# A change to a kernel

A Trainium2 kernel in raw Bass. Each change is traced through the code before it is run; then its result is given, and at the end why.

## The inputs

From the reference program:

~~~python
kernel_name = 'mk_conv_seq_d2_conv_nchw64_d1e6c0'
~~~

The reference program's inputs, by name, type and shape:

~~~text
x: float32 [16, 64, 128, 128]
L0_conv_lpf: float32 [7]
L1_conv_fg_w1: float32 [16, 64]
L1_conv_fg_w2: float32 [64, 16]
L1_conv_q_w: float32 [64, 64]
L1_conv_q_b: float32 [64]
L1_conv_sr1_w: float32 [64, 64, 8, 8]
L1_conv_sr1_b: float32 [64]
L1_conv_ln1_g: float32 [64]
L1_conv_ln1_b: float32 [64]
L1_conv_kv1_w: float32 [64, 128]
L1_conv_kv1_b: float32 [128]
L1_conv_sr2_w: float32 [64, 64, 16, 16]
L1_conv_sr2_b: float32 [64]
L1_conv_ln2_g: float32 [64]
L1_conv_ln2_b: float32 [64]
L1_conv_kv2_w: float32 [64, 128]
L1_conv_kv2_b: float32 [128]
L1_conv_dw_w: float32 [64, 1, 3, 3]
L1_conv_proj_w: float32 [64, 64]
L1_conv_proj_b: float32 [64]
~~~

## The kernel

This version passes the check below. Parts that the changes do not touch are left out, as marked.

~~~python
from contextlib import ExitStack
import numpy as np
import concourse.bass as bass
from concourse import mybir
F32 = mybir.dt.float32
BF16 = mybir.dt.bfloat16
ALU = mybir.AluOpType
ACT = mybir.ActivationFunctionType
AX = mybir.AxisListType
B, C, S = 16, 64, 128
NPIX = S * S
HALF = NPIX // 2
RANK = NPIX // 2
KH = 65
STEPS = 26
WAITS = 4
AHEAD = 2
WEIGHS = (2, 4, 7)
# ... lines 19 to 27 stand in the diff
MID = 5
BIG = 2.0 ** 100
SMALL = {}
_off = 0
for _n, _w in (("ident", 128), ("pair", 128), ("ones64", 64), ("cdft", 128), ("sdft", 128), ("nsdft", 128),
               ("fdft", 128), ("edft", 128), ("halves", STEPS + 1), ("swap", 128),
               ("ut", 266), ("d0", 64), ("d1", 64), ("ur", 80), ("dbd", 96), ("dxr", 128), ("dbz", 96), ("bdm", 80), ("w1", 32), ("w2", 128), ("qw", 128), ("qb", 1),
               ("sr1b", 1), ("sr2b", 1), ("ln1g", 1), ("ln1b", 1), ("ln2g", 1), ("ln2b", 1),
               ("kv1w", 128), ("kv2w", 128), ("k1b", 1), ("v1b", 1), ("k2b", 1), ("v2b", 1),
               ("dw", 9), ("pw", 128), ("pb", 64)):
    SMALL[_n] = (_off, _w)
    _off += _w
NSMALL = _off
SIGNALS = (
    "up_ps t1 tm yw_ps yr dn_ps vt tr_ps vv vr z_ps zz xr ru_ps rt rw_ps ry rd_ps rb mw_ps my mb mv_ps mq mz_ps mzz zcl zst0 zst1 zst2 zst3 zad "
    "md_v md_p md_cv md_ca md_s md_r md_fs md_g md_lift md_raise md_ta md_tb md_got md_mm md_row md_end "
# ... lines 44 to 50 left out
def program(nc, xa, xb, lev, msel, xh, small, sr1w, sr2w, out, nb=B):
    ctx = ExitStack()
    with ctx:
# ... lines 54 to 56 left out
        R5 = sb("R5", [128, 2048])
        R6 = sb("R6", [128, 8192])
        R1 = sb("R1", [128, 10240])
        R2 = sb("R2", [128, 8448])
        Z = sb("Z", [128, C, S])
        R4 = sb("R4", [128, 8448])
        W = sb("Wk", [128, 3072])
        st = sb("st", [128, 80])
        sB = sb("sB", [128, C])
        ones = sb("ones", [64, 128])
        row = sb("row", [1, 128])
        selk = sb("selk", [64, 3, 4, 96], BF16)
        KST = sb("KST", [104, 4, 320], BF16)
        identb = sb("identb", [128, 128], BF16)
        pairb = sb("pairb", [128, 64], BF16)
        ps = ctx.enter_context(nc.psum_tensor("ps", [128, 8, 512], F32))
        def c(name, rows=128):
# ... lines 74 to 81 stand in the diff
        XH = [(R4, R2)[k // 4][:, o:o + 1024].rearrange("p (c w) -> p c w", c=8)
              for k, o in enumerate([0, 1024, 2048, 3072, 4352, 5376, 6400, 7424])]
        SP = R1[:, 0:2 * C * KH].rearrange("p (c s k) -> p c s k", c=C, s=2)
        MAG = R4[:, 0:66 * C].rearrange("p (k c) -> p k c", c=C)
        GATE = R4[:, 66 * C:132 * C].rearrange("p (c k) -> p c k", c=C)
        MAGT = R2[:, 0:33 * 128]
        HID = R2[:, 33 * 128:33 * 128 + 1152]
        XF = R2[:, 0:S * C].rearrange("p (w c) -> p w c", c=C)
        XFT = R4[:, 0:64 * S].rearrange("p (v h) -> p v h", h=S)
        PB = R1[:, :].rearrange("p (b k n) -> p b k n", b=2, k=10)
        T1 = [R1[:, 532 * i:532 * i + 532].rearrange("p (h c n) -> p h c n", h=2, c=2) for i in range(2)]
        Y = [R1[:, 1064 + 1024 * i:2088 + 1024 * i].rearrange("p (j n) -> p j n", j=2) for i in range(2)]
        VT = [R1[:, 3112 + 512 * i:3624 + 512 * i] for i in range(2)]
        V = [R1[:, 4136 + 1024 * i:5160 + 1024 * i].rearrange("p (h g n) -> p h g n", h=2, g=4) for i in range(2)]
        XR = R4[:, 4224:4320].rearrange("p (g w) -> p g w", w=6)
        T1R = R4[0:96, 4320:4581]
# ... lines 98 to 104 left out
        ZS = R1[:, 6184:8232].rearrange("p (g w) -> p g w", g=16)
# ... lines 106 to 118 left out
        TAP1 = R1[:, 0:2048].rearrange("p (t o) -> p t o", o=64)
        TAP2 = R1[:, 2048:10240].rearrange("p (t o) -> p t o", o=64)
        QH = [R5[:, 0:1024].bitcast(BF16), R4[:, 0:1024].bitcast(BF16)]
        QM = [R5[:, 1024:2048].bitcast(BF16), R4[:, 1024:2048].bitcast(BF16)]
# ... lines 123 to 134 left out
        (up_ps, t1, tm, yw_ps, yr, dn_ps, vt, tr_ps, vv, vr, z_ps, zz, xr, ru_ps, rt, rw_ps, ry, rd_ps, rb,
         mw_ps, my, mb, mv_ps, mq, mz_ps, mzz, zcl, zst0, zst1, zst2, zst3, zad,
         md_v, md_p, md_cv, md_ca, md_s, md_r, md_fs, md_g, md_lift, md_raise, md_ta, md_tb, md_got, md_mm, md_row, md_end,
# ... lines 138 to 147 left out
        NT = 4 * NU
        o9, _ = SMALL["dw"]
        segs = ((0, 256, "1", VP1, 16), (256, 320, "2", VP2, 8))
        lo, cnt, gg, hi = st[:, 0:1], st[:, 64:80], st[:, 9:10], st[:, 11:12]
        pm, other, hs = st[:, 12:14], st[:, 14:16], st[:, 16:16 + STEPS + 1]
        mm, mids, lift, uu = st[:, 52:60], st[:, 46:48], st[:, 48:49], st[:, 10:11]
        m1 = st[:, 50:54]
        def P0(n, rows=128):
            return ps[0:rows, 7, 496:496 + n]
        class Bank7:
            def __init__(self):
                self.reader, self.asked = None, 0
            def free(self, e):
                if self.reader:
                    e.wait_ge(*self.reader)
            def ask(self):
# ... lines 164 to 201 stand in the diff
            b7.reader = (md_r, STEPS + 1)
            b7.free(e)
            e.matmul(P0(1), lhsT=c("pair"), rhs=cnt[:, 0:1], start=True, stop=True).then_inc(md_p, 1)
            b7.ask()
            e.wait_ge(md_row, 1)
            b7.free(e)
            e.transpose(ps[0:1, 7, 384:512], pm[:, 0:1], c("ident")).then_inc(md_p, 1)
            b7.ask()
            yield
            e.wait_ge(md_row, 2)
            b7.free(e)
            e.matmul(P0(1, 64), lhsT=row[0:1, 0:64], rhs=ones[0:1, 0:1], start=True, stop=True).then_inc(md_p, 1)
            b7.ask()
            yield
            e.wait_ge(md_row, 3)
# ... lines 217 to 223 stand in the diff
                e.wait_ge(md_v, 2 + k)
                for i, (o1, o2) in enumerate(SIGNS):
                    if k or i:
# ... lines 227 to 242 stand in the diff
                    e.wait_ge(md_raise, k)
                e.tensor_scalar(lift, gg, FEWER, BIG, ALU.is_lt, ALU.mult).then_inc(md_lift, 1)
                e.wait_ge(md_lift, 2 * k + 1)
                e.tensor_tensor(lift, lift, mid, ALU.add).then_inc(md_lift, 1)
            for i in range(9):
                if i < 8:
                    e.wait_ge(md_ta, i + 1)
                    if i > 1:
                        e.wait_ge(md_mm, i - 1)
                    e.tensor_tensor(TF[i % 2], MF[i % 2], xc[:, 1024 * i:1024 * i + 1024], ALU.add).then_inc(md_tb, 1)
                yield
                if i > 0:
                    yield
            yield
            yield
        def dve_median(e, halves):
            for k in range(4):
                if halves[k // 2] is not None and k % 2 == 0:
# ... lines 261 to 267 stand in the diff
            e.wait_ge(md_p, 1)
            e.tensor_copy(other[:, 0:1], P0(1)).then_inc(md_g, 1)
            e.wait_ge(md_g, 1)
            e.tensor_tensor(hi, other[:, 0:1], pm[:, 0:1], ALU.max).then_inc(md_got, 1)
            e.wait_ge(md_got, 5)
            e.tensor_scalar(hs, c("halves"), hi, None, ALU.mult).then_inc(md_v, 1)
            for k in range(STEPS):
                mid, then = mids[:, k % 2:k % 2 + 1], mids[:, (k + 1) % 2:(k + 1) % 2 + 1]
                e.wait_ge(md_v, 2 + k)
                for i, (o0, o1) in enumerate(MASKS):
                    e.tensor_scalar(MK[i], xc[:, o0:o1], mid, 2.0, ALU.is_le, ALU.mult).then_inc(md_cv, 1)
# ... lines 279 to 288 stand in the diff
                    e.wait_ge(md_g, 2 + k)
                    e.tensor_scalar(uu, gg, FEWER, hs[:, k + 1:k + 2], ALU.is_lt, ALU.mult).then_inc(md_got, 1)
                    e.wait_ge(md_got, 6 + k)
                    e.scalar_tensor_tensor(then, uu, hs[:, k + 2:k + 3], mid, ALU.subtract, ALU.add).then_inc(md_v, 1)
            e.wait_ge(md_lift, 2 * STEPS)
            e.tensor_tensor(hi, hi, lift, ALU.min).then_inc(md_v, 1)
            e.wait_ge(md_v, STEPS + 2)
            for i in range(9):
                if i < 8:
                    if i > 1:
                        e.wait_ge(md_tb, i - 1)
                        e.wait_ge(md_fs, i - 1)
                    e.tensor_scalar(MF[i % 2], xc[:, 1024 * i:1024 * i + 1024], hi, BIG, ALU.is_le, ALU.mult).then_inc(md_ta, 1)
                yield
                if i > 0:
                    e.wait_ge(md_tb, i)
                    e.tensor_reduce(mm[:, i - 1:i], TF[(i - 1) % 2], axis=AX.X, op=ALU.min).then_inc(md_mm, 1)
                    yield
            e.wait_ge(md_fs, 8)
            e.tensor_reduce(cnt[:, 0:1], ps[:, 7, 336:464], axis=AX.X, op=ALU.add).then_inc(md_r, 1)
            e.wait_ge(md_mm, 8)
            e.tensor_reduce(pm[:, 0:1], mm, axis=AX.X, op=ALU.min).then_inc(md_row, 1)
# ... lines 311 to 316 left out
            yield
# ... lines 318 to 320 left out
            e.tensor_scalar(gg[0:64], gg[0:64], -0.5, 0.5, ALU.mult, ALU.add).then_inc(md_got, 1)
# ... lines 322 to 324 left out
            e.tensor_tensor(q, v2, hi[0:64], ALU.add).then_inc(md_got, 1)
# ... lines 326 to 329 left out
            yield
# ... lines 331 to 339 left out
        def add_median(e, k):
            e.tensor_tensor(XH[k], XH[k], sB[:, 8 * k:8 * k + 8].unsqueeze(2).to_broadcast([128, 8, 128]), ALU.add)
# ... lines 342 to 356 left out
        def tensor(e):
            b7 = Bank7()
            med = pe_median(e, b7)
            def slot(n):
                for _ in range(n):
                    next(med, None)
            def rest_up(b):
                e.wait_ge(xr, b + 1)
                b7.free(e)
                e.matmul(ps[0:96, 7, 0:261], lhsT=XR.rearrange("p g w -> p (g w)"), rhs=ut[:, 0:261],
                         start=True, stop=True).then_inc(ru_ps, 1)
                b7.reader = (rt, b + 1)
            def rest_across(b):
                b7.free(e)
                e.wait_ge(rt, b + 1)
                e.matmul(ps[0:80, 7, 0:261], lhsT=c("ur", 96), rhs=T1R, start=True, stop=True).then_inc(rw_ps, 1)
                b7.reader = (ry, b + 1)
            def rest_down(b):
                b7.free(e)
# ... lines 376 to 380 left out
                b7.reader = (rb, b + 1)
            def mid_up(b):
                b7.free(e)
# ... lines 384 to 388 left out
                b7.reader = (my, b + 1)
            def mid_across(b):
                b7.free(e)
# ... lines 392 to 397 left out
                b7.reader = (mq, b + 1)
            def mid_down(b):
                b7.free(e)
                e.wait_ge(mq, b + 1)
                e.matmul(ps[0:96, 7, 0:128], lhsT=c("dbz", 80), rhs=VM, start=True, stop=True).then_inc(mz_ps, 1)
                b7.reader = (mzz, b + 1)
            for n in range(P + 5):
                if n < P and n % 8 < 3:
                    (rest_up, rest_across, rest_down)[n % 8](n // 8)
                if n < P:
                    if n:
                        e.wait_ge(t1, n)
                    for i in range(2):
                        x = XH[n // 4][:, 2 * (n % 4) + i, :]
                        for j in range(2):
                            r = slice(64 * j, 64 * j + 64)
# ... lines 414 to 419 stand in the diff
                    if m:
                        e.wait_ge(yr, m)
                    for j in range(2):
                        r = slice(64 * j, 64 * j + 64)
                        op = e.matmul(ps[:, 2 + j, :].rearrange("p (c h n) -> p c h n", c=2, h=2),
                                      lhsT=ut[r, 133 * j:133 * j + 128],
                                      rhs=T1[m % 2][r].rearrange("p h c n -> p c h n")[:, :, :, 0:128], start=True, stop=True)
                    op.then_inc(yw_ps, 1)
                slot(1 if n > 1 else 0)
                m = n - 2
                if 0 <= m < P:
                    e.wait_ge(yr, m + 1)
                    if m:
                        e.wait_ge(vt, m)
                    for j in range(2):
                        op = e.matmul(ps[64 * j:64 * j + 64, 4, :], lhsT=c(f"d{j}"), rhs=Y[m % 2][:, j, :],
                                      start=True, stop=True)
                    op.then_inc(dn_ps, 1)
                m = n - 4
                if 0 <= m < P and m % 2:
                    gq = m // 2
                    e.wait_ge(vr, m + 1)
                    if gq:
                        e.wait_ge(zz, gq)
                    for j in range(2):
# ... lines 445 to 450 stand in the diff
                    if m:
                        e.wait_ge(vv, m)
                    for i in range(4):
                        op = e.transpose(ps[:, 5, 128 * i:128 * i + 128], VT[m % 2][:, 128 * i:128 * i + 128], c("ident"))
                    op.then_inc(tr_ps, 1)
                if n >= 8 and n % 8 < 3:
                    (mid_up, mid_across, mid_down)[n % 8](n // 8 - 1)
                slot(1 if n > 1 else 0)
            for n in range(17):
                slot(1)
                if n < 16:
                    k = n % 2
                    e.wait_ge(zz, n + 1)
                    e.wait_ge(zad, n + 1)
                    if n > 1:
                        e.wait_ge(s1, n - 1)
                    else:
                        e.wait_ge(t1, P)
                        e.wait_ge(yr, P)
                    for i in range(4):
# ... lines 471 to 476 stand in the diff
                    pr = ps[:, 2 + k, 0:260].rearrange("p (g k) -> p g k", g=4)
                    pi = ps[:, 4 + k, 0:260].rearrange("p (g k) -> p g k", g=4)
                    e.wait_ge(s1, m + 1)
                    if m > 1:
                        e.wait_ge(sq, m - 1)
                        e.wait_ge(im, m - 1)
                    else:
                        e.wait_ge(vt, P)
                        e.wait_ge(vv, P)
                    e.matmul(pr, lhsT=c("cdft"), rhs=S1[k][:, :, 0, :], start=True, stop=False)
# ... lines 487 to 492 stand in the diff
                k, np_ = grp % 2, 4 if grp < 8 else 1
                if grp > 1:
                    e.wait_ge(mgt, grp - 1)
                else:
                    e.wait_ge(im, 16)
                for i in range(np_):
# ... lines 499 to 504 stand in the diff
                if grp == 0:
                    e.wait_ge(s1, 16)
                if grp == 8:
                    e.wait_ge(gelu, 1)
                op = e.matmul(ps[32 * g4:32 * g4 + 32, k, 0:w], lhsT=c("w1"), rhs=MAGT[:, 512 * grp:512 * grp + w],
                              start=True, stop=True)
                if g4 == 3 or grp == 8:
                    op.then_inc(h_ps, 1)
                slot(1)
            for grp in range(9):
                k, np_ = grp % 2, 4 if grp < 8 else 1
                e.wait_ge(gelu, grp // 4 + 1)
                if grp > 1:
                    e.wait_ge(sig, grp - 1)
                else:
                    e.wait_ge(sq, 16)
                for i in range(np_):
                    op = e.matmul(
                        ps[:, 2 + k, 128 * i:128 * i + 128],
# ... lines 524 to 529 stand in the diff
                    k = m % 2
                    e.wait_ge(av, m + 1)
                    if m > 1:
                        e.wait_ge(rr, m - 1)
                    else:
                        e.wait_ge(gelu, 3)
                    for i in range(4):
                        even, odd = (ps[64 * j:64 * j + 64, k, 128 * i:128 * i + 128] for j in range(2))
                        e.matmul(even, lhsT=GG[k][:, i, 0, 0:64], rhs=c("cdft"), start=True, stop=False)
                        e.matmul(odd, lhsT=GG[k][:, i, 1, 1:65], rhs=c("cdft"), start=True, stop=False)
                        e.matmul(even, lhsT=GG[k][:, i, 1, 0:64], rhs=c("nsdft"), start=False, stop=True)
                        op = e.matmul(odd, lhsT=GG[k][:, i, 0, 1:65], rhs=c("sdft"), start=False, stop=True)
                    op.then_inc(inv_ps, 1)
                m = n - 2
                if 0 <= m:
                    k = m % 2
                    e.wait_ge(rr, m + 1)
                    if m > 1:
                        e.wait_ge(xf, m - 1)
# ... lines 549 to 555 stand in the diff
            for grp in range(16):
                k = grp % 4
                if grp > 3:
                    if k % 2:
                        e.wait_ge(xfa, grp // 4 * 2 - 1 + k // 2)
                    else:
                        e.wait_ge(xfd, grp // 4 * 2 - 1 + k // 2)
                elif k == 2:
                    e.wait_ge(mgt, 9)
                elif k == 3:
                    e.wait_ge(md_end, 1)
                for i in range(4):
                    v = 4 * grp + i
                    op = e.transpose(ps[:, 4 + k, 128 * i:128 * i + 128], XF[:, 2 * v:2 * v + 2, :].rearrange("p w c -> p (w c)"),
                                     c("ident"))
                op.then_inc(xt_ps, 1)
            b6, b7 = [(xfd, 8)], [(xfa, 8)]
            def stage(g, j, bk):
                v0 = 16 * g + 4 * j
                bank = b7 if bk == 7 else b6
# ... lines 576 to 610 left out
            for half in range(2):
                for i, (s0, s1_, n, vp, w) in enumerate(segs):
                    o, _ = SMALL[f"kv{n}w"]
# ... lines 614 to 659 left out
            def values():
# ... lines 661 to 664 left out
                b7[0] = (vx, 1)
            def weigh(t, i):
                k = t % 2
                if i == 0:
# ... lines 669 to 671 left out
                    e.wait_ge(*b7[0])
# ... lines 673 to 676 left out
                if i == 2:
                    op.then_inc(pv_ps, 1)
                    b7[0] = (ou, t + 1)
# ... lines 680 to 713 left out
                        maxima(ahead // 4, ahead % 4, w)
                    if w == 1 and t and t + AHEAD - 1 < NT:
                        lay_max(t + AHEAD - 1)
                    if w in WEIGHS and prev:
                        weigh(t - 1, WEIGHS.index(w))
                    if w == 4 and done2:
                        turn_back(t - 2)
                    if w == 6 and done2:
                        project_out(t - 2)
                    if w == 9 and prev:
                        denominators(t - 1)
                    if (t, w) in STAGES:
                        stage(*STAGES[t, w])
        def vector(e):
            med = dve_median(e, [None, in_xc[1]])
            def slot(n):
# ... lines 730 to 735 stand in the diff
                    if b:
                        e.wait_ge(rw_ps, b)
                    e.tensor_copy(T1R, ps[0:96, 7, 0:261]).then_inc(rt, 1)
                if n < P and n % 8 == 2:
                    b = n // 8
                    e.wait_ge(rd_ps, b + 1)
# ... lines 742 to 754 stand in the diff
                    e.wait_ge(z_ps, gq + 1)
# ... lines 756 to 761 stand in the diff
                    e.wait_ge(tr_ps, m + 1)
                    if gq > 1:
                        e.wait_ge(z_ps, gq - 1)
                    e.tensor_copy(V[gq % 2][:, :, o:o + 2, :],
                                  ps[:, 5, :].rearrange("p (c h n) -> p h c n", c=2, h=2)).then_inc(vv, 1)
                if n >= 8 and n % 8 == 1:
                    b = n // 8 - 1
                    e.wait_ge(mv_ps, b + 1)
                    if b:
                        e.wait_ge(mz_ps, b)
                    e.tensor_copy(VM, ps[0:80, 7, 0:128]).then_inc(mq, 1)
                slot(1 if n > 1 else 0)
            for i in range(2):
                e.memset(S1[i][:, :, 0, 64:65], 0.0)
            for n in range(17):
                slot(1)
                if n < 16:
                    k = n % 2
                    e.wait_ge(f_ps, n + 1)
                    if n > 1:
                        e.wait_ge(im_ps, n - 1)
# ... lines 783 to 793 stand in the diff
                e.wait_ge(mt_ps, grp + 1)
# ... lines 795 to 801 stand in the diff
                    k, s4 = n % 2, slice(4 * n, 4 * n + 4)
                    if n == 0:
                        e.wait_ge(sig, 9)
                        e.wait_ge(mag, 16)
                        e.wait_ge(im, 16)
                    if n > 1:
                        e.wait_ge(inv_ps, n - 1)
                    e.tensor_tensor(GG[k], SP[:, s4, :, :], GATE[:, s4, 0:65].unsqueeze(2).to_broadcast([128, 4, 2, 65]),
# ... lines 810 to 816 stand in the diff
                                    ALU.add).then_inc(xf, 1)
            for _ in med:
                pass
            for grp in range(0, 16, 2):
                e.wait_ge(xt_ps, grp + 1)
                if grp == 0:
                    e.wait_ge(av, 16)
                e.tensor_copy(XFT[:, 4 * grp:4 * grp + 4, :],
                              ps[:, 4 + grp % 4, :].rearrange("p (v h) -> p v h", h=S)).then_inc(xfd, 1)
            def stage(g, j, bk):
                o = 512 * j
                e.wait_ge(qh, 4 * g + j + 1)
                if 4 * g + j > 1:
                    e.wait_ge(ql, 4 * g + j - 1)
                e.scalar_tensor_tensor(RS[j % 2], ps[:, bk, :], c("qb"), QH[g == 2][:, o:o + 512],
                                       ALU.add, ALU.subtract).then_inc(qr, 1)
            for j in range(4):
# ... lines 834 to 837 left out
                e.tensor_tensor(zj, zj, c("pb").unsqueeze(2).to_broadcast([128, C, 32]), ALU.add).then_inc(zb, 1)
# ... lines 839 to 843 left out
            e.tensor_scalar(XS[:, 0:256], ps[0:64, 2, 0:256], c("sr1b", 64), None, ALU.add)
            e.tensor_scalar(XS[:, 256:320], ps[0:64, 2, 256:320], c("sr2b", 64), None, ALU.add).then_inc(kd, 1)
# ... lines 846 to 850 left out
            e.tensor_scalar(XQ[:, :], ps[0:64, 1, 0:320], 1e-5, None, ALU.add).then_inc(kd, 1)
# ... lines 852 to 856 left out
            for s0, s1_, n, vp, w in segs:
                op = e.tensor_scalar(XN[:, s0:s1_], XN[:, s0:s1_], c(f"ln{n}g", 64), c(f"ln{n}b", 64), ALU.mult, ALU.add)
            op.then_inc(kd, 1)
            for i, (s0, s1_, n, vp, w) in enumerate(segs):
                e.wait_ge(kp, 4 + i)
                op = e.tensor_scalar(KK[:, s0:s1_], ps[0:64, 4 * i, s0:s1_], c(f"k{n}b", 64), 0.25, ALU.add, ALU.mult)
# ... lines 863 to 871 left out
            def maxima(u, s4, i):
                g, h0, blk_, bq = 32 * u + 8 * s4 + i, 2 * (i % 2), i // 2, i % 2
                e.wait_ge(mx_ps, g + 1)
                e.tensor_reduce(MX[(4 * u + s4) % 2][:, blk_, h0:h0 + 2], ps[:, 2 + 2 * bq:4 + 2 * bq, 0:320],
                                axis=AX.X, op=ALU.max).then_inc(mx, 1)
# ... lines 877 to 909 left out
            def project_out(t):
# ... lines 911 to 916 left out
                e.tensor_tensor(zo_, ps[:, 6, 0:256].rearrange("p (w c) -> p c w", w=4), zo_, ALU.add).then_inc(zo, 1)
# ... lines 918 to 937 left out
        def scalar(e):
            med = act_median(e)
            def slot(n):
                for _ in range(n):
                    next(med, None)
            for n in range(P + 5):
                if n < P and n % 8 == 1:
                    b = n // 8
                    e.wait_ge(rw_ps, b + 1)
                    if b:
                        e.wait_ge(rd_ps, b)
                        e.wait_ge(mb, b)
                    e.activation(YR, ps[0:80, 7, 0:261], ACT.Relu, scale=4.0).then_inc(ry, 1)
                if n < P:
                    e.wait_ge(up_ps, n + 1)
                    if n > 1:
# ... lines 954 to 960 stand in the diff
                    if m > 1:
                        e.wait_ge(dn_ps, m - 1)
                    e.activation(Y[m % 2], ps[:, 2:4, :], ACT.Relu, scale=4.0).then_inc(yr, 1)
                if n >= 8 and n % 8 == 0:
                    b = n // 8 - 1
                    e.wait_ge(mw_ps, b + 1)
                    if b:
                        e.wait_ge(mv_ps, b)
                    e.activation(YM.rearrange("p j n -> p (j n)"), ps[:, 7, 0:160], ACT.Relu, scale=4.0).then_inc(my, 1)
                if n >= 8 and n % 8 == 2:
                    b = n // 8 - 1
                    e.wait_ge(mz_ps, b + 1)
# ... lines 973 to 981 stand in the diff
                    e.wait_ge(re_ps, m + 1)
                    if m == 0:
                        e.wait_ge(tm, P)
                    e.activation(SP[:, 4 * m:4 * m + 4, 0, :], pr, ACT.Copy)
# ... lines 986 to 996 stand in the diff
                    rows, o = 128 if grp < 8 else 32, 512 * (grp // 4)
                    e.wait_ge(h_ps, grp // 4 + 1)
                    e.activation(HID[0:rows, o:o + w], ps[0:rows, k, 0:w], ACT.Gelu).then_inc(gelu, 1)
                slot(1)
            for grp in range(9):
                np_ = 4 if grp < 8 else 1
# ... lines 1003 to 1008 stand in the diff
                    e.wait_ge(inv_ps, m + 1)
                    if m > 1:
# ... lines 1011 to 1017 stand in the diff
                e.wait_ge(xt_ps, grp + 1)
                if grp == 1:
                    e.wait_ge(av, 16)
                e.activation(XFT[:, 4 * grp:4 * grp + 4, :], ps[:, 4 + grp % 4, :].rearrange("p (v h) -> p v h", h=S),
                             ACT.Copy).then_inc(xfa, 1)
            def stage(g, j, bk):
                o = 512 * j
                e.wait_ge(q_ps, 4 * g + j + 1)
                if j == 0:
                    free_levels(e, g)
                e.activation(QH[g == 2][:, o:o + 512], ps[:, bk, :], ACT.Identity, bias=c("qb")).then_inc(qh, 1)
            for j in range(4):
                stage(0, j, 6)
            e.wait_ge(c1_ps, 1)
            e.wait_ge(xt_ps, 16)
            e.activation(XP[:, 0:256], ps[:, 0, 0:256], ACT.Copy).then_inc(ka, 1)
# ... lines 1034 to 1074 left out
        def gpsimd(e):
            med = pool_median(e)
            def slot(n):
                for _ in range(n):
                    next(med, None)
            def gather(b):
                if b:
                    e.wait_ge(ru_ps, b)
                for i in range(2):
                    op = e.tensor_copy(XR[:, 8 * i:8 * i + 8, :], XH[2 * b + i][:, :, 61:67])
                op.then_inc(xr, 1)
            e.memset(ZS, 0.0).then_inc(zcl, 1)
            gather(0)
            for n in range(P + 5):
                if n < P:
                    b, o = n // 8, 2 * (n % 8)
                    e.wait_ge(t1, n + 1)
                    if b > 1 and o == 0:
                        e.wait_ge(mw_ps, b - 1)
                    e.tensor_tensor(T1M[b % 2][:, o:o + 2, :], T1[n % 2][:, 0, :, 128:133], T1[n % 2][:, 1, :, 128:133],
# ... lines 1095 to 1101 stand in the diff
                    if b:
                        e.wait_ge(mv_ps, b)
                    e.tensor_tensor(BD, c("bdm", 80).rearrange("p (g y) -> p g y", y=MID),
                                    YR[:, 128:133].unsqueeze(1).to_broadcast([80, 16, MID]), ALU.mult).then_inc(mb, 1)
                m = n - 3
                if 0 <= m < P:
                    gq, o, b = m // 2, 2 * (m % 2), m // 8
                    e.wait_ge(vv, m + 1)
                    e.wait_ge(rb, b + 1)
                    part = V[gq % 2][:, :, o:o + 2, 61:67]
                    e.tensor_tensor(part, part, RB[b % 2][:, :, 2 * (m % 8):2 * (m % 8) + 2, :], ALU.add).then_inc(vr, 1)
                if n >= 12 and n % 8 > 3:
                    b, i = n // 8 - 1, n % 8 - 4
                    e.wait_ge(zst[b], 96)
                    e.wait_ge(zz, 4 * b + 4)
# ... lines 1117 to 1125 stand in the diff
                    e.wait_ge(im, m + 1)
                    e.tensor_tensor(SQI[k], SP[:, 4 * m:4 * m + 4, 1, :], SP[:, 4 * m:4 * m + 4, 1, :], ALU.mult).then_inc(sqi, 1)
                    e.wait_ge(sqi, m + 1)
                    e.wait_ge(sq, m + 1)
# ... lines 1130 to 1139 stand in the diff
                o = 512 * j
                mid, low = QM[g == 2][:, o:o + 512], QL[g == 2][:, o:o + 512]
                e.wait_ge(qr, 4 * g + j + 1)
                if j == 0:
                    free_levels(e, g)
                e.tensor_copy(mid, RS[j % 2]).then_inc(qm, 1)
                e.wait_ge(qm, 4 * g + j + 1)
                e.tensor_tensor(low, RS[j % 2], mid, ALU.subtract).then_inc(ql, 1)
            for j in range(4):
                stage(0, j, 6)
            steps = 0
            e.wait_ge(ka, 4)
            for i, (s0, s1_, n, vp, w) in enumerate(segs):
                dst = (VS[:, 0:256] if n == "1" else VS[:, 256:320]).rearrange("p (a b) -> p a b", a=w)
                for t9 in range(9):
                    dx, dy = t9 // 3, t9 % 3
# ... lines 1156 to 1159 left out
                    if t9:
                        e.wait_ge(kg, steps)
                        e.tensor_tensor(dst, dst, part, ALU.add).then_inc(kg, 1)
# ... lines 1163 to 1224 left out
        def first_tensor(e):
            e.wait_ge(in_c, 16)
            e.wait_ge(vm, 1)
            for _ in pe_median(e, Bank7()):
                pass
        def first_vector(e):
# ... lines 1231 to 1236 left out
            e.tensor_copy(pairb[:, :], c("pair")[:, 0:64])
            e.memset(ones[:, :], 1.0).then_inc(vm, 1)
            e.memset(st[:, 60:61], 0.0).then_inc(stored, 16)
            for _ in dve_median(e, in_xc):
                pass
        def first_scalar(e):
            e.wait_ge(in_xc[0], 32)
            e.wait_ge(in_xc[1], 32)
            for _ in act_median(e):
                pass
        def first_gpsimd(e):
            e.wait_ge(in_xc[0], 32)
            e.wait_ge(in_xc[1], 32)
            for _ in pool_median(e):
# ... lines 1251 to 1376 left out
~~~

## The check

Each version is built for the chip and then run in the instruction-level simulator with its race detector on. The run must end, and the outputs must be finite and agree with the reference within bounds. A version can fail by a data race, a semaphore race, a deadlock, NaN or inf, wrong values, a read of memory that it has not written, or a refusal by the build. The simulator fills memory that was never written with NaN and refuses most reads of bytes that still belong to an earlier tile. The race detector takes semaphore waits and drains, with what follows from them, as order. Queue order serves between TensorE's matmuls and transposes, except in the row-tile case below; on another engine it does not order a compute instruction's write after an earlier compute instruction's read, whatever the distance. It also counts as data races, when nothing orders them, two engines on one PSUM bank and 32-partition quadrant, reads included; two matmuls from different row tiles of one tiling mode into one bank and quadrant; and two Pool instructions in which different Q7 cores both read or both write the same 16 partitions, the cores being counted from each operand's start partition. A wait on an engine's compute instruction covers its earlier compute instructions. Most reads of SBUF or PSUM bytes last written under another tensor's name are refused, padding included.

## Change 1, to the kernel above

~~~diff
--- before.py
+++ after.py
@@ -19,9 +19,9 @@
 STAGES = {(0, 2): (1, 0, 6), (0, 6): (1, 1, 6), (1, 4): (1, 2, 6), (1, 9): (1, 3, 7),
           **{(8 * g - 12 + j, 9): (g, j, 7) for g in (2, 3) for j in range(4)}}
 LOADS = {u: 2 if u == 2 else 4 * u - 8 for u in range(2, 8)}
-MASKS = ((0, 2560), (4096, 6656))
-SIGNS = ((2560, 4096), (6656, 8192))
-SUM = 160
+SUM = 116
+MASKS = ((0, 22 * SUM), (4096, 4096 + 22 * SUM))
+SIGNS = ((22 * SUM, 4096), (4096 + 22 * SUM, 8192))
 SIGNED = sum(b - a for a, b in SIGNS)
 FEWER = 2.0 * (RANK - SIGNED)
 P = C // 2
@@ -74,8 +74,8 @@
             o, w = SMALL[name]
             return cst[0:rows, o:o + w]
         xc = R6[:, :]
-        MK = [R5[:, 0:1280].bitcast(BF16), R1[:, 8320:9600].bitcast(BF16)]
-        junka = R5[:, 1280:2048].bitcast(BF16)
+        MK = [R5[:, 0:11 * SUM].bitcast(BF16), R1[:, 8320:8320 + 11 * SUM].bitcast(BF16)]
+        junka = R5[:, 11 * SUM:2048].bitcast(BF16)
         MF = [R5[:, 512 * i:512 * i + 512].bitcast(BF16) for i in range(2)]
         TF = [R5[:, 1024:2048], R1[:, 8320:9344]]
         dg = R5[0:64, 0:64]
@@ -164,38 +164,44 @@
                 self.asked += 1
                 self.reader = (md_g, self.asked)
         def pe_median(e, b7):
-            def sums(mask, width, first, last):
+            def sums(mask, at, width, first=True, last=True):
                 n = mask.shape[1] // (2 * width)
                 for q in range(n):
                     for j in range(2):
                         o = width * (2 * q + j)
-                        op = e.matmul(ps[64 * j:64 * j + 64, 7, 336:336 + width], lhsT=pairb[:, :], rhs=mask[:, o:o + width],
+                        op = e.matmul(ps[64 * j:64 * j + 64, 7, at:at + width], lhsT=pairb[:, :], rhs=mask[:, o:o + width],
                                       start=first and q == 0, stop=last and q == n - 1)
                 return op
-            for _ in range(4):
+            for _ in range(8):
                 yield
             e.wait_ge(md_v, 1)
             b7.free(e)
             e.matmul(P0(1), lhsT=c("swap"), rhs=pm[:, 0:1], start=True, stop=True).then_inc(md_p, 1)
             b7.ask()
             for k in range(STEPS):
-                yield
-                yield
+                for _ in range(3):
+                    yield
+                e.wait_ge(md_cv, 2 * k + 1)
+                b7.free(e)
+                sums(MK[0], 264, SUM)
+                for _ in range(2):
+                    yield
                 e.wait_ge(md_cv, 2 * k + 2)
                 b7.free(e)
-                sums(MK[0], SUM, True, False)
-                sums(MK[1], SUM, False, True).then_inc(md_s, 1)
+                sums(MK[1], 264 + SUM, SUM).then_inc(md_s, 1)
                 b7.reader = (md_r, k + 1)
-                yield
+                for _ in range(2):
+                    yield
                 e.wait_ge(md_ca, 2 * k + 2)
                 b7.free(e)
                 e.matmul(P0(3), lhsT=c("pair"), rhs=cnt[:, 0:3], start=True, stop=True).then_inc(md_p, 1)
                 b7.ask()
+                yield
             for i in range(9):
                 if i < 8:
                     e.wait_ge(md_ta, i + 1)
                     b7.free(e)
-                    sums(MF[i % 2], 128, i == 0, i == 7).then_inc(md_fs, 1)
+                    sums(MF[i % 2], 336, 128, i == 0, i == 7).then_inc(md_fs, 1)
                 yield
                 if i > 0:
                     yield
@@ -217,7 +223,7 @@
             b7.free(e)
             e.matmul(ps[:, 7, 448:512], lhsT=ones[:, :], rhs=dg, start=True, stop=True).then_inc(md_p, 1)
         def act_median(e):
-            for _ in range(4):
+            for _ in range(8):
                 yield
             for k in range(STEPS):
                 mid = mids[:, k % 2:k % 2 + 1]
@@ -227,16 +233,16 @@
                         e.wait_ge(md_ca, 2 * k + i)
                     e.activation(junka[:, 0:o2 - o1], xc[:, o1:o2], ACT.Sign, bias=mid, scale=-1.0,
                                  accum_out=cnt[:, 1 + i:2 + i]).then_inc(md_ca, 1)
-                    yield
-                yield
+                    for _ in range(4):
+                        yield
             for _ in range(17 + 2):
                 yield
         def pool_median(e):
-            for _ in range(4):
+            for _ in range(8):
                 yield
             for k in range(STEPS):
                 mid = mids[:, k % 2:k % 2 + 1]
-                for i in range(3):
+                for _ in range(8):
                     yield
                 e.wait_ge(md_g, 2 + k)
                 if k:
@@ -261,7 +267,8 @@
                     e.wait_ge(halves[k // 2], 32)
                 e.tensor_reduce(m1[:, k:k + 1], xc[:, 2048 * k:2048 * k + 2048], axis=AX.X, op=ALU.max,
                                 apply_absolute_value=True).then_inc(md_got, 1)
-                yield
+                for _ in range(2):
+                    yield
             e.wait_ge(md_got, 4)
             e.tensor_reduce(pm[:, 0:1], m1, axis=AX.X, op=ALU.max).then_inc(md_v, 1)
             e.memset(mids[:, 0:1], 0.0)
@@ -279,10 +286,12 @@
                     if i == 0 and k:
                         e.wait_ge(md_lift, 2 * k)
                         e.tensor_tensor(hi, hi, lift, ALU.min).then_inc(md_raise, 1)
+                    for _ in range(2 + 2 * i):
+                        yield
+                e.wait_ge(md_s, k + 1)
+                e.tensor_reduce(cnt[:, 0:1], ps[:, 7, 264:264 + 2 * SUM], axis=AX.X, op=ALU.add).then_inc(md_r, 1)
+                for _ in range(2):
                     yield
-                e.wait_ge(md_s, k + 1)
-                e.tensor_reduce(cnt[:, 0:1], ps[:, 7, 336:336 + SUM], axis=AX.X, op=ALU.add).then_inc(md_r, 1)
-                yield
                 e.wait_ge(md_p, 2 + k)
                 e.tensor_reduce(gg, P0(3), axis=AX.X, op=ALU.add).then_inc(md_g, 1)
                 if k < STEPS - 1:
@@ -414,6 +423,7 @@
                             op = e.matmul(ps[:, j, 133 * i:133 * i + 133], lhsT=x[r, :], rhs=ut[r, 133 * j:133 * j + 133],
                                           start=True, stop=True)
                     op.then_inc(up_ps, 1)
+                slot(1 if n > 1 else 0)
                 m = n - 1
                 if 0 <= m < P:
                     e.wait_ge(t1, m + 1)
@@ -445,6 +455,7 @@
                         op = e.matmul(ps[64 * j:64 * j + 64, 6, :], lhsT=c(f"d{j}"), rhs=V[gq % 2][:, j, :, :],
                                       start=True, stop=True)
                     op.then_inc(z_ps, 1)
+                slot(1 if n > 1 else 0)
                 m = n - 3
                 if 0 <= m < P:
                     e.wait_ge(vt, m + 1)
@@ -471,6 +482,7 @@
                         op = e.matmul(ps[:, k, 128 * i:128 * i + 128], lhsT=Z[:, 4 * n + i, :], rhs=c("fdft"),
                                       start=True, stop=True)
                     op.then_inc(f_ps, 1)
+                slot(1)
                 m = n - 1
                 if m >= 0:
                     k = m % 2
@@ -487,6 +499,7 @@
                     e.matmul(pr[:, :, 1:65], lhsT=c("sdft"), rhs=S1[k][:, :, 1, 0:64], start=False, stop=True).then_inc(re_ps, 1)
                     e.matmul(pi, lhsT=c("nsdft"), rhs=S1[k][:, :, 0, :], start=True, stop=False)
                     e.matmul(pi[:, :, 1:65], lhsT=c("cdft"), rhs=S1[k][:, :, 1, 0:64], start=False, stop=True).then_inc(im_ps, 1)
+                slot(1)
             e.wait_ge(sqt, 2)
             e.wait_ge(mz, 1)
             for grp in range(9):
@@ -499,6 +512,7 @@
                     op = e.transpose(ps[:, 5 + k, 128 * i:128 * i + 128],
                                      MAG[:, 2 * (4 * grp + i):2 * (4 * grp + i) + 2, :].rearrange("p k c -> p (k c)"), c("ident"))
                 op.then_inc(mt_ps, 1)
+                slot(1)
             for grp in range(9):
                 g4, k, w = grp % 4, (grp // 4) % 2, 512 if grp < 8 else 128
                 e.wait_ge(mgt, grp + 1)
@@ -524,6 +538,7 @@
                         lhsT=HID[32 * (grp % 4):32 * (grp % 4) + 32, 512 * (grp // 4) + 128 * i:512 * (grp // 4) + 128 * i + 128],
                         rhs=c("w2")[32 * (grp % 4):32 * (grp % 4) + 32, :], start=True, stop=True)
                 op.then_inc(g_ps, 1)
+                slot(1)
             for n in range(18):
                 m = n - 1
                 if 0 <= m < 16:
@@ -549,7 +564,7 @@
                     else:
                         e.wait_ge(sig, 9)
                     e.matmul(ps[:, 2 + k, :], lhsT=c("edft"), rhs=RR[k], start=True, stop=True).then_inc(xi_ps, 1)
-                    slot(1)
+                    slot(2)
             for _ in med:
                 pass
             e.wait_ge(xf, 16)
@@ -730,6 +745,7 @@
                 for _ in range(n):
                     next(med, None)
             for n in range(P + 5):
+                slot(1 if n > 1 else 0)
                 if n < P and n % 8 == 0:
                     b = n // 8
                     e.wait_ge(ru_ps, b + 1)
@@ -742,13 +758,13 @@
                     if b > 1:
                         e.wait_ge(vr, 8 * b - 8)
                     e.tensor_copy(RB[b % 2].rearrange("p h g w -> p (h g w)"), ps[:, 7, 0:192]).then_inc(rb, 1)
-                slot(1 if n > 1 else 0)
                 m = n - 2
                 if 0 <= m < P:
                     e.wait_ge(dn_ps, m + 1)
                     if m > 1:
                         e.wait_ge(tr_ps, m - 1)
                     e.tensor_copy(VT[m % 2], ps[:, 4, :]).then_inc(vt, 1)
+                slot(1 if n > 1 else 0)
                 m = n - 4
                 if 0 <= m < P and m % 2:
                     gq = m // 2
@@ -756,6 +772,7 @@
                     if gq == 0:
                         e.wait_ge(stored, 16)
                     e.tensor_copy(Z[:, 4 * gq:4 * gq + 4, :], ps[:, 6, :].rearrange("p (g w) -> p g w", g=4)).then_inc(zz, 1)
+                slot(1 if n > 1 else 0)
                 m = n - 3
                 if 0 <= m < P:
                     gq, o = m // 2, 2 * (m % 2)
@@ -783,11 +800,13 @@
                     elif n == 0:
                         e.wait_ge(z_ps, 16)
                     e.tensor_copy(S1[k][:, :, :, 0:64], ps[:, k, :].rearrange("p (g h k) -> p g h k", g=4, h=2)).then_inc(s1, 1)
+                slot(1)
                 m = n - 1
                 if m >= 0:
                     e.wait_ge(im_ps, m + 1)
                     e.tensor_copy(SP[:, 4 * m:4 * m + 4, 1, :],
                                   ps[:, 4 + m % 2, 0:260].rearrange("p (g k) -> p g k", g=4)).then_inc(im, 1)
+                slot(1)
             e.memset(MAG[:, 65:66, :], 0.0).then_inc(mz, 1)
             for grp in range(9):
                 np_ = 4 if grp < 8 else 1
@@ -795,7 +814,8 @@
                 if grp == 0:
                     e.wait_ge(xr, 4)
                 e.tensor_copy(MAGT[:, 512 * grp:512 * grp + 128 * np_], ps[:, 5 + grp % 2, 0:128 * np_]).then_inc(mgt, 1)
-            for grp in range(9):
+                slot(1)
+            for grp in range(18):
                 slot(1)
             for n in range(18):
                 if n < 16:
@@ -810,7 +830,7 @@
                                     ALU.mult).then_inc(av, 1)
                 m = n - 2
                 if 0 <= m:
-                    slot(1)
+                    slot(2)
                     e.wait_ge(xi_ps, m + 1)
                     e.tensor_tensor(XF[:, :, 4 * m:4 * m + 4].rearrange("p w g -> p g w"),
                                     ps[:, 2 + m % 2, :].rearrange("p (g w) -> p g w", g=4), Z[:, 4 * m:4 * m + 4, :],
@@ -954,7 +974,7 @@
                         e.wait_ge(yw_ps, n - 1)
                         e.wait_ge(tm, n - 1)
                     e.activation(T1[n % 2].rearrange("p h c n -> p h (c n)"), ps[:, 0:2, 0:266], ACT.Copy).then_inc(t1, 1)
-                slot(1 if n > 1 else 0)
+                slot(2 if n > 1 else 0)
                 m = n - 1
                 if 0 <= m < P:
                     e.wait_ge(yw_ps, m + 1)
@@ -973,9 +993,9 @@
                     if b > 1:
                         e.wait_ge(zst[b - 2], 96)
                     e.activation(ZM[b % 2], ps[0:96, 7, 0:128], ACT.Copy).then_inc(mzz, 1)
-                slot(1 if n > 1 else 0)
+                slot(2 if n > 1 else 0)
             for n in range(17):
-                slot(1)
+                slot(2)
                 m = n - 1
                 if m >= 0:
                     pr = ps[:, 2 + m % 2, 0:260].rearrange("p (g k) -> p g k", g=4)
@@ -986,11 +1006,14 @@
                     if m > 1:
                         e.wait_ge(mag, m - 1)
                     e.activation(SQR[m % 2], pr, ACT.Square).then_inc(sq, 1)
+                slot(1)
                 for x in ([m - 1] if m < 15 else [m - 1, m]) if m > 0 else []:
                     if x % 8 == 7:
                         mg = MAG[:, 0:65, 4 * (x - 7):4 * (x + 1)]
                         e.wait_ge(mag, x + 1)
                         e.activation(mg, mg, ACT.Sqrt).then_inc(sqt, 1)
+            for grp in range(9):
+                slot(1)
             for grp in range(9):
                 if grp % 4 == 3 or grp == 8:
                     k, w = (grp // 4) % 2, 512 if grp < 8 else 128
@@ -1003,6 +1026,7 @@
                 e.wait_ge(g_ps, grp + 1)
                 e.activation(GATE[:, :, 8 * grp:8 * grp + 2 * np_].rearrange("p c k -> p k c"),
                              ps[:, 2 + grp % 2, 0:128 * np_].rearrange("p (k c) -> p k c", c=C), ACT.Sigmoid).then_inc(sig, 1)
+                slot(1)
             for n in range(18):
                 m = n - 1
                 if 0 <= m < 16:
@@ -1011,7 +1035,7 @@
                         e.wait_ge(xi_ps, m - 1)
                     e.activation(RR[m % 2], ps[:, m % 2, :], ACT.Copy).then_inc(rr, 1)
                 if n >= 2:
-                    slot(1)
+                    slot(2)
             for _ in med:
                 pass
             for grp in range(1, 16, 2):
@@ -1095,7 +1119,7 @@
                                     ALU.add).then_inc(tm, 1)
                     if o == 14 and b < 3:
                         gather(b + 1)
-                slot(1 if n > 1 else 0)
+                slot(2 if n > 1 else 0)
                 if n < P and n % 8 == 2:
                     b = n // 8
                     e.wait_ge(ry, b + 1)
@@ -1117,9 +1141,9 @@
                     for q in range(i, i + 1 if b < 3 else 4):
                         rows = Z[:, 16 * b + 4 * q:16 * b + 4 * q + 4, :]
                         e.tensor_tensor(rows, rows, ZS[:, 4 * q:4 * q + 4, :], ALU.add).then_inc(zad, 1)
-                slot(1 if n > 1 else 0)
+                slot(2 if n > 1 else 0)
             for n in range(17):
-                slot(1)
+                slot(3)
                 m = n - 1
                 if m >= 0:
                     k = m % 2
@@ -1130,10 +1154,10 @@
                     e.tensor_tensor(MAG[:, 0:65, 4 * m:4 * m + 4].rearrange("p k g -> p g k"), SQR[k], SQI[k],
                                     ALU.add).then_inc(mag, 1)
             for grp in range(9):
-                slot(1)
+                slot(3)
             for n in range(18):
                 if n >= 2:
-                    slot(1)
+                    slot(2)
             for _ in med:
                 pass
             def stage(g, j, bk):
~~~

### Trace

1. Hunks in order:
- Constants: SUM=116; masks (0,2552), (4096,6648); signs (2552,4096), (6648,8192).
- Views: `MK` in R5 and R1, `junka` in R5.
- `pe_median`: `sums` takes `at`; mask 0 goes to bank 7 cols 264:380, mask 1 to 380:496; new wait `md_cv` 2k+1; 8 yields per step.
- `act_median`, `pool_median`: 8 lead yields, 8 per step.
- `dve_median`: 8 lead yields; reduces cols 264:496.
- Slots added on tensor, vector, scalar and gpsimd; the vector's first slot moves ahead of its T1R and RB copies.

2. Shapes. 22·116 = 2552, and `n = mask.shape[1] // (2 * width)` = 2552/232 = 11 exactly, so chunks 0..21 are all summed. `MK[0]` is R5[0:1276], 2552 bf16. `junka` is R5[1276:2048], 772 words = 1544 bf16; each sign range is 4096-2552 = 1544, an exact fit. `MK[1]` is R1[8320:9596], inside the old 9600 end, so no unseen R1 neighbour is newly touched.

3. Count. SIGNED = 3088. A mask gives 2 per hit; a sign gives 2·hit minus 1. With two partitions per channel, 2·count = gg + 2·3088, and count < RANK is gg < 2(RANK-3088), which is `FEWER`. It stays consistent.

4. PSUM columns: 264+116 = 380, 380+116 = 496; `P0(3)` is 496:499; rest_* uses 0:261. Does a later start=True damage the mask 0 sums? The Trainium skill's PSUM page says `first_mm` clears bits, not data. Each half now opens and closes inside one segment (`first and q == 0`, `last and q == n - 1`), so nothing accumulates after foreign matmuls. j=0 and j=1 use partitions 0:64 and 64:128, different quadrants. The final MF group does span slots, and is examined in step 9.

5. Bank 7 conflicts. Mask 0 sums leave `b7.reader` unchanged. In rest_*, mid_* and the steps every printed PE write there calls `b7.free`, and each but the mask 0 sums names its reader. Mask 0 sums first wait on the latest reader. If rest_across follows, its free is already satisfied; it sets (ry,b+1), and the mask 1 sums wait for that. The DVE reduce waits `md_s`, which covers the mask 0 sums, earlier on PE. rest_across (K=96) directly behind the mask 0 sums (K=128) is a new pair: both start at row 0 and K=96 spans more than 64 rows, so no second row tile is visible and queue order serves.

6. Does the pair matmul see cnt[:,0]? Its free waits (md_r,k+1), or after mid_across (mq,b+1); mid_across itself first calls `b7.free(e)` on md_r. Closed. cnt[:,1:3] is guarded by `md_ca` 2k+2. MK[0] is rewritten in step k+1 only after md_p 2+k, which follows both sums. The mids, gg and cnt reuse follows the same chain plus `md_lift` 2k.

7. Segment numbers. PE: swap 9, mask 0 sums 8k+12, mask 1 sums 8k+14, pair 8k+16. DVE: mask 0 8k+9, mask 1 8k+11, reduce 8k+15, gg 8k+17. ACT: signs 8k+9 and 8k+13. Pool: lift 8k+17. Every wait points to an earlier segment, or to the same one at 8k+17: DVE gives md_g, Pool gives md_lift, DVE then does `hi`. At 9, DVE gives md_v 1, PE md_p 1.

8. First phase: four slots per trip from n=2. Segment 9 is slot A of trip 4; gg falls in slot A of even trips N.
- N=8: PE's rest_up waits md_g from the pair at D of trip 7. DVE now runs slot A before `wait_ge(ru_ps, b + 1)`, so md_g comes first. DVE then waits for Pool's lift; Pool needs t1 9, hence ACT's T1(8), hence PE's up(8), which follows rest_up and needs no later DVE work.
- N=10: rest_down waits md_g; DVE gives it in A before the RB copy.
- Trip 9: rest_across needs rt from trip 8; mask 1 sums at B need ry, which ACT issues before its slots; DVE's reduce at C needs only that md_s. mid_across needs md_r, then the pair at D needs mq; DVE copies VM before its D. Its vv needs PE's tr_ps, which precedes PE's D.
- Trip 8, D: mask 0 sums need my, given by ACT before its last slots.
- Pool's vr of trip N-1 needs DVE's vv of N-1, past DVE's slot C, whose md_s comes from PE slot B. No cycle.
- Trips 32 to 34 have only mid_*; the same relations hold.

9. Later phases. Slots: 35·4 = 140 on all engines; 17·3 = 51 on all, giving 191; then 27 each (PE 9+9+9, DVE 9+18, ACT 9+9+9, Pool 9·3), giving 218; last loop 16·2, giving 250.
- FFT trip n: PE's f(n) precedes slot b and DVE's s1(n) too; im(n-1) precedes c on both. Pool's slots precede its work, which needs only im and sq of that trip. ACT's Sqrt at n=16 needs mag 16, issued after Pool's slot c(16), as ACT's wait is.
- Gate phases: PE's matmul, DVE's copy and ACT's gelu or sigmoid come before the matching slots; at grp 8 gelu 1 was given at ACT's grp 3.
- Last loop: xi(m) precedes PE's slots and DVE's slots precede xf(m). Of xf, PE needs only m-1.
- PE's steps end at 216; the MF loop starts at 217, where DVE gives md_g, takes Pool's final lift and gives md_ta 1. By then FFT, gate and inverse matmuls use banks 0 to 6 only, so nothing clears the MF group. Bank 7 returns at xt grp 3, behind `md_end` 1.

10. Tail: PE, ACT, DVE and Pool drain after their last loop trip; DVE's last xf needs xi_ps 16, issued before PE's drain. The first program runs the generators without slots, so only step 7's order matters. MF and TF over old MK and `junka` follow md_g, hence md_s and md_ca.

11. Semaphores: `md_cv` 2k+1 and 2k+2 are ordered increments of one engine. Mid_* operands at lines 376 to 397 are left out; nothing rests on them.

12. No fault emerges. The riskiest new access is the mask 0 sum surviving in bank 7 while rest_across and the mask 1 sums run; the closed group, `b7.free(e)` before each and `e.wait_ge(md_s, k + 1)` before the reduce close it. The next risk is the slot interleave, which traces without a cycle. The forecast is a pass.

Verdict before the run: it passes the check (chance of passing: 88 in 100).

### Result

The version passed the check. It also gave the right result on a Trainium2 chip.

## Why change 1 passed

A near version deadlocked:

~~~text
DeadlockException: Deadlock detected!
simulate(): machine quiescent with 26 timeline(s) still parked — deadlock:
  Core 0: DVE waits for PE, PE waits for DVE.
  The program has branches, so an instruction said to be still to come may never run.
  Core 0: DVE is stuck at I-4605 (EventSemaphore, just before kernel.py:753): ru_ps (Sem113) is 1 and must be >= 2. PE I-6370 (Matmult, kernel.py:375) adds 1 on each pass of its loop, and PE is stuck in that loop at I-6586; 3 more instructions would add to it.
[cut]
~~~

From that version to this one (the hunks that bear on the fault; 3 others are left out):

~~~diff
--- before.py
+++ after.py
@@ -165,10 +165,10 @@
                 self.reader = (md_g, self.asked)
         def pe_median(e, b7):
-            def sums(mask, width, first, last):
+            def sums(mask, at, width, first=True, last=True):
                 n = mask.shape[1] // (2 * width)
                 for q in range(n):
                     for j in range(2):
                         o = width * (2 * q + j)
-                        op = e.matmul(ps[64 * j:64 * j + 64, 7, 336:336 + width], lhsT=pairb[:, :], rhs=mask[:, o:o + width],
+                        op = e.matmul(ps[64 * j:64 * j + 64, 7, at:at + width], lhsT=pairb[:, :], rhs=mask[:, o:o + width],
                                       start=first and q == 0, stop=last and q == n - 1)
                 return op
@@ -184,10 +184,10 @@
                 e.wait_ge(md_cv, 2 * k + 1)
                 b7.free(e)
-                sums(MK[0], SUM, True, False)
+                sums(MK[0], 264, SUM)
                 for _ in range(2):
                     yield
                 e.wait_ge(md_cv, 2 * k + 2)
                 b7.free(e)
-                sums(MK[1], SUM, False, True).then_inc(md_s, 1)
+                sums(MK[1], 264 + SUM, SUM).then_inc(md_s, 1)
                 b7.reader = (md_r, k + 1)
                 for _ in range(2):
@@ -290,5 +290,5 @@
                         yield
                 e.wait_ge(md_s, k + 1)
-                e.tensor_reduce(cnt[:, 0:1], ps[:, 7, 336:336 + SUM], axis=AX.X, op=ALU.add).then_inc(md_r, 1)
+                e.tensor_reduce(cnt[:, 0:1], ps[:, 7, 264:264 + 2 * SUM], axis=AX.X, op=ALU.add).then_inc(md_r, 1)
                 for _ in range(2):
                     yield
@@ -746,4 +746,5 @@
                     next(med, None)
             for n in range(P + 5):
+                slot(1 if n > 1 else 0)
                 if n < P and n % 8 == 0:
                     b = n // 8
@@ -758,5 +759,4 @@
                         e.wait_ge(vr, 8 * b - 8)
                     e.tensor_copy(RB[b % 2].rearrange("p h g w -> p (h g w)"), ps[:, 7, 0:192]).then_inc(rb, 1)
-                slot(1 if n > 1 else 0)
                 m = n - 2
                 if 0 <= m < P:
~~~

The tightest place is trip n=8 of the first phase. PE sends the pair matmul of k=1 in its fourth slot of trip 7 (segment 8k+16 = 24) and `b7.ask()` makes `md_g` the reader. `rest_up(1)` opens trip 8 with `b7.free(e)`, so PE waits there for DVE's `e.tensor_reduce(gg, P0(3), ...)`, segment 25, DVE's first slot of trip 8. The line that keeps this right is `slot(1 if n > 1 else 0)` as the first line of DVE's loop, ahead of `e.wait_ge(ru_ps, b + 1)`.

In the near version that slot stood behind the T1R and RB copies. DVE waited for `ru_ps` to be 2, while the matmul that adds it stood behind PE's wait for `md_g`, which only DVE could give. The message shows this: DVE parked with `ru_ps` at 1, PE parked, each waiting for the other. That PE's I-6586 is the `md_g` wait is likely; the message does not name its semaphore. The rule, from code and message: an in-order queue must issue the read that frees the bank before it waits for the bank's next write.

A second risk was closed too. The near version kept one accumulation group open while `rest_across` (trip 9) put a `start=True` matmul into bank 7, which clears its bits (PSUM page). A group of its own for each mask, opened and closed in one segment and in columns of its own, removes that; what the open group would have done in the near version was never observed, since it deadlocked.

The trace in hindsight. The forecast was right. Step 8 decided it: "DVE now runs slot A before `wait_ge(ru_ps, b + 1)`, so md_g comes first" is exactly what the near version lacked. Step 4 closed the accumulation risk. Recounting gives the same segments (12, 14, 16, 17 for k=0), 140, 191, 218 and 250 slots, and 2552, 1544 and 496 for the shapes.

One slip, harmless: step 11, "Mid_* operands at lines 376 to 397"; 376 to 380 lie in `rest_down`, and the mid_* gaps are 384 to 388 and 392 to 397. Step 8's claims for `rest_down`, `mid_up` and `mid_across` lean in part on waits left out there; the pass settles them for the simulator, and the chip run gave the right result.

To carry over. When work is interleaved by slots into in-order queues that share a PSUM bank, check at each trip that the engine freeing the bank issues that read before its own wait for the bank's next matmul. Check also that no accumulation group stays open across a slot in which another `start=True` matmul enters the same bank and quadrants.
